# A change to a kernel

A Trainium2 kernel in raw Bass. Each change is traced through the code before it is run; then its result is given, and at the end why.

## The inputs

From the reference program:

~~~python
kernel_name = 'mk_prb_d4_jaxref_r8_4db829'
~~~

The reference program's inputs, by name, type and shape:

~~~text
L0_attn_x: float32 [4, 512, 256]
L0_attn_Wq: float32 [256, 256]
L0_attn_bq: float32 [256]
L0_attn_Wk: float32 [256, 256]
L0_attn_bk: float32 [256]
L0_attn_Wv: float32 [256, 256]
L0_attn_bv: float32 [256]
L0_attn_Wo: float32 [256, 256]
L0_attn_bo: float32 [256]
L0_ffn_w_gate_up: float32 [2048, 256]
L0_ffn_w_proj: float32 [256, 1024]
L1_attn_Wq: float32 [256, 256]
L1_attn_Wk: float32 [256, 256]
L1_attn_Wv: float32 [256, 256]
L1_attn_Wo: float32 [256, 256]
L1_attn_conv_w: float32 [256, 4]
L1_attn_conv_b: float32 [256]
L1_attn_Wig: float32 [256, 256]
L1_attn_b_ig: float32 [256]
L1_attn_Wog: float32 [256, 256]
L1_attn_b_og: float32 [256]
L1_attn_Wg: float32 [16, 256]
L1_attn_b_g: float32 [16]
L1_attn_gn_w: float32 [256]
L1_attn_gn_b: float32 [256]
L1_attn_mn_w: float32 [256]
L1_attn_mn_b: float32 [256]
L1_ffn_input_ids: int32 [4, 128]
L1_ffn_gate_w: float32 [16, 256]
L1_ffn_gate_b: float32 [16]
L1_ffn_W1: float32 [16, 176, 256]
L1_ffn_W3: float32 [16, 176, 256]
L1_ffn_W2: float32 [16, 256, 176]
L1_ffn_Ws1: float32 [176, 256]
L1_ffn_Ws3: float32 [176, 256]
L1_ffn_Ws2: float32 [256, 176]
L2_attn_wq: float32 [256, 256]
L2_attn_wk: float32 [256, 256]
L2_attn_wv: float32 [256, 256]
L2_attn_wo: float32 [256, 256]
L2_ffn_gate_cp: float32 [2033]
L2_ffn_up_cp: float32 [2033]
L2_ffn_down_cp: float32 [2033]
L3_attn_Wq: float32 [256, 256]
L3_attn_bq: float32 [256]
L3_attn_Wk: float32 [256, 256]
L3_attn_bk: float32 [256]
L3_attn_Wv: float32 [256, 256]
L3_attn_bv: float32 [256]
L3_attn_Wo: float32 [256, 256]
L3_attn_bo: float32 [256]
L3_ffn_router_w: float32 [8, 256]
L3_ffn_shared_gate: float32 [176, 256]
L3_ffn_shared_up: float32 [176, 256]
L3_ffn_shared_down: float32 [256, 176]
L3_ffn_w_gate: float32 [8, 176, 256]
L3_ffn_w_up: float32 [8, 176, 256]
L3_ffn_w_down: float32 [8, 256, 176]
~~~

## The kernel

This version passes the check below. Parts that the changes do not touch are left out, as marked.

~~~python
from itertools import product
import numpy as np
import concourse.bass as bass
from concourse import mybir
from concourse.alu_op_type import AluOpType as ALU
ACT = mybir.ActivationFunctionType
AX = mybir.AxisListType
F32 = mybir.dt.float32
F32R = mybir.dt.float32r
BF16 = mybir.dt.bfloat16
I32 = mybir.dt.int32
U32 = mybir.dt.uint32
P = 128
BATCH, T, C = 4, 512, 256
KC = C // P
TT = T // P
NT = BATCH * TT
H, D = 16, 16
G = 4
STACK = 64
# ... lines 21 to 24 left out
HID = 4 * C
UNITS = HID // P
I = 176
E1, CAP = 16, 128
SLOTS = E1 * CAP
E3 = 8
SMALL = 64 + I - P
SHARED = 2 * P + SMALL
MIX = E3 + E3 // 2
# ... lines 34 to 36 left out
B = range(BATCH)
HEADS = (0, 3)
ALL = range(4)
PAIRS = range(2)
def keys(*ranges):
    return list(product(*ranges))
PARTS = {
# ... lines 44 to 57 left out
    "DVE": {
# ... lines 59 to 69 left out
        "cubic": keys(range(4)), "spline_sum": keys(range(4), range(3)),
        "merge_low": keys(PAIRS), "qk2_low": keys(B), "v2_out": keys(B, PAIRS), "top2": keys(B, range(TT)), "weight2": keys(B, range(TT)),
        "vote_a": keys(B), "vote_b": keys(B), "mixed": keys(B, range(MIX)),
    },
    "ACT": {
        "tern_cast": keys(range(12)), "tern_mean": keys(range(12)), "norm": keys(ALL, B, range(TT)), "turned": keys(ALL, B),
        "biased": keys(B, PAIRS), "q_high": keys(HEADS, B, PAIRS), "exp": keys(HEADS, B, range(G), range(TT), PAIRS), "summed": keys(HEADS, B, range(G)),
        "rowed": keys((0, 1, 3), B), "tanh": keys((0, 2), B, range(UNITS)), "high": keys((0, 2), B, range(UNITS)), "square": keys(B, range(UNITS)),
        "proj_out": keys(B, range(TT)), "convd": keys(B, range(KC)), "gate_sig": keys(B, range(4)), "gamma_out": keys(B), "qk_square": keys(B), "norm_root": keys(B),
        "mem_out": keys(B, PAIRS), "group_square": keys(B, PAIRS, PAIRS), "group_root": keys(B, PAIRS, PAIRS), "shared_tanh": keys((1, 3), B, PAIRS),
        "logit_rows": keys(B), "route_exp": keys(B), "route_ln": keys(B), "route_root": keys(B),
# ... lines 81 to 100 left out
DUE = {name: [int(turn) for turn in turns.split()] for name, turns in {
# ... lines 102 to 174 left out
    "vote_a": "583 650 711 780",
    "vote_b": "584 651 716 784",
    "mixed": "607 608 609 610 611 612 614 615 617 619 620 621 652 642 674 673 677 675 680 678 683 681 688 691 717 720 755 754 758 756 760 759 762 761 764 763 787 786 826 827 828 829 835 833 837 834 838 841",
    "tern_cast": "0 1 9 10 13 20 17 21 33 24 27 51",
    "tern_mean": "2 4 14 12 16 22 19 23 37 26 35 52",
    "norm": "6 7 8 5 47 48 40 42 73 74 69 68 87 91 84 89 139 170 179 142 244 238 232 221 329 333 330 336 371 375 369 372 497 498 500 499 509 506 511 514 535 517 521 520 544 565 537 543 568 571 569 567 603 604 598 602 620 622 637 634 668 659 661 674",
    "turned": "11 70 130 185 281 317 339 380 501 529 572 599 621 656 724 789",
    "biased": "629 632 662 677 728 733 791 795",
    "q_high": "18 15 83 76 140 137 192 196 631 636 670 686 732 737 794 800",
    "exp": "60 59 61 62 64 65 67 66 79 78 82 80 85 86 88 90 92 93 97 95 102 99 103 100 108 110 107 106 117 119 118 120 133 134 136 135 152 151 154 155 157 156 164 165 172 175 173 178 182 180 184 181 187 186 188 193 198 197 199 200 201 203 205 204 218 215 219 217 220 222 226 225 227 228 231 230 233 234 237 236 242 241 245 243 248 247 249 250 254 253 257 256 258 260 261 262 267 269 265 271 272 273 274 275 276 280 278 279 283 282 284 285 286 287 288 290 292 291 293 294 298 295 296 299 300 301 304 303 655 654 657 658 663 660 665 664 666 667 671 669 672 673 675 676 680 682 681 684 687 685 688 689 691 690 694 692 696 695 699 698 715 716 713 718 720 719 722 723 727 725 730 731 729 735 736 734 741 738 740 742 744 745 748 747 751 753 754 755 756 757 759 758 761 762 763 764 767 765 768 769 771 770 772 773 774 784 792 776 793 796 801 797 802 799 805 803 813 812 809 810 814 815 817 816 819 820 821 822 824 823 825 826 831 829 830 832 834 833 836 835 841 843 844 846 848 847 852 849 855 853 854 858 860 862 861 863",
    "summed": "71 94 105 121 169 183 195 206 229 240 251 264 277 289 297 306 678 679 693 701 726 739 750 760 775 798 806 818 828 842 856 865",
    "rowed": "126 209 268 312 374 413 427 456 702 766 827 868",
    "tanh": "25 28 36 34 43 45 53 55 72 75 98 111 112 115 125 127 138 141 147 148 159 160 166 168 189 190 211 207 214 235 252 263 505 512 519 516 525 523 528 532 547 542 550 551 555 557 559 563 580 576 585 578 590 587 594 591 601 600 607 610 613 624 617 626",
    "high": "30 31 41 38 46 49 56 63 96 101 109 113 116 122 128 129 145 146 150 153 161 163 174 176 208 202 212 210 224 239 255 270 507 515 524 522 527 526 540 538 548 549 553 554 556 560 561 566 583 577 586 581 592 589 596 593 606 608 611 615 616 625 623 628",
# ... lines 189 to 250 left out
class Turns:
    def __init__(self, parts, due):
        self.order, self.engine, self.count, self.turn = {}, {}, {}, {}
        for engine, table in parts.items():
# ... lines 255 to 266 left out
    def before(self, one, other):
        return self.turn[one] < self.turn[other]
JOINT = {name: joint for joint, names in {
    "route_pe": ("count", "logit_turn"),
    "routed": ("route_b", "route_c", "route_d", "route_e"), "route_act": ("logit_rows", "route_exp", "route_ln", "route_root"),
    "expert_pe": ("expert_turn", "expert_in", "expert_fold", "expert_out"), "expert_dve": ("expert_gated", "expert_folded"),
    "expert_act": ("expert_turned", "expert_silu", "expert_y"),
    "vote_dve": ("vote_a", "vote_b"), "vote_act": ("vote_exp", "comb_out"), "grouped": ("centre", "spread", "scaled", "gate_rows"),
    "group_act": ("group_square", "group_root"), "normed_keys": ("norm_sum", "norm_inv", "admitted"),
    "spline_dve": ("cubic", "spline_sum"), "set_up": ("set_dve", "half"), "attended_x": ("based", "with_xn"), "pool_flow": ("flow_kv", "flow", "weighted"), "pool_clears": ("mean_root", "spare_clear", "clear"), "tern_dve": ("tern_scaled", "split_first"), "tern_act": ("tern_cast", "tern_mean"),
    "qk_norms": ("qk_square", "norm_root"), "proj_pe2": ("merge", "qk2", "v2"), "attend_pe2": ("score2", "probs_turn"), "attend_dve2": ("merge_low", "qk2_low", "v2_out", "top2", "weight2"),
    "attend_act2": ("merge_high", "qk2_out", "exp2", "probs_out"), "proj_pe1": ("proj", "gate", "gamma"), "flow_pe": ("inflow_turn", "mem_turn"), "proj_act1": ("proj_out", "convd", "gate_sig", "gamma_out"),
}.items() for name in names}
# ... lines 280 to 288 left out
TAKEN = {name: [int(bank) for bank in banks] for name, banks in {
# ... lines 290 to 319 left out
    "probs_turn": "7676676767776766",
    "comb_turn": "6766",
    "mix": "402402020240040402024220200402424220022402004224",
}.items()}
FREED = {
    "tern_sum": lambda j: [("tern_mean", (j,))],
    "turn": lambda k, b: [("turned", (k, b))] + [("cut_low", (k, b))] * (k != 1),
    "qk": lambda k, b, i: [("q_high", (k, b, i)), ("q_low", (k, b, i))] if k == 0 else [("biased", (b, i))],
    "vals": lambda k, b, i: [("v_out", (k, b, 2 * i + n)) for n in PAIRS],
    "score": lambda k, b, g, p, qt: [("top", (k, b, g, p, qt))],
    "prob": lambda k, b, g, kt, p: [("exp", (k, b, g, kt, p))],
    "weigh": lambda k, b, g, kt: [("summed", (k, b, g))],
    "back": lambda k, b, g: [("headed", (k, b, g))],
    "rows": lambda k, b: [("rowed", (k, b))],
# ... lines 334 to 360 left out
        self.engine, self.step, self.steps, self.passed = engine, step, 0, {}
    def wait_ge(self, sem, value):
        if value > self.passed.get(id(sem), 0):
            self.engine.wait_ge(sem, value)
            self.passed[id(sem)] = value
    def up(self):
        self.steps += 1
        return self.step, 1
# ... lines 369 to 374 left out
        for engine, order in self.turns.order.items():
# ... lines 376 to 393 left out
    def at(self, name, *key):
        joint, count = self.joint[name, key]
        return self.sem(joint), count
    def done(self, name):
        return self.sem(JOINT.get(name, name)), 1
# ... lines 399 to 404 left out
    def last(self, name, places):
        return max((self.at(name, *key) for key in places), key=lambda wait: wait[1])
# ... lines 407 to 458 left out
        before, n = self.uses(k, b, g)
# ... lines 460 to 473 left out
class Memory:
    def __init__(self, nc):
        self.nc = nc
        sb = self.at
# ... lines 478 to 481 left out
        self.groups, self.earlier, self.ones16 = sb("groups", 17.25, [P, P], BF16), sb("earlier", 17.5, [P, P], BF16), sb("ones16", 17.75, [P, P], BF16)
# ... lines 483 to 491 left out
        self.cut_high, self.cut_low = sb("cut_high", 36, [P, KC, T], F32R), sb("cut_low", 40, [P, KC, T], F32R)
        self.raw, self.turned_raw = sb("raw", 44, [P, KC, T]), [sb(f"turned_raw{i}", 166 + 4 * i, [P, KC, T]) for i in range(2)]
        self.q_high = [sb(f"q_high{i}", 52 + 4 * i, [P, KC, T], F32R) for i in range(2)]
# ... lines 495 to 506 left out
        self.wqk, self.wqk_high = {0: sb("wqk0", 128, [P, KC, 2 * C]), 3: sb("wqk3", 130, [P, KC, 2 * C])}, {0: sb("wqk0_high", 28, [P, KC, 2 * C], F32R), 3: sb("wqk3_high", 178, [P, KC, 2 * C], F32R)}
        self.wv, self.wv_high = {0: sb("wv0", 132, [P, KC, C]), 3: sb("wv3", 184.0625, [P, KC, C + E3])}, {0: sb("wv0_high", 100, [P, KC, C], F32R), 3: sb("wv3_high", 182, [P, KC, C + E3], F32R)}
        self.wqk_low = {0: sb("wqk0_low", 128, [P, KC, 2 * C], F32R), 3: sb("wqk3_low", 130, [P, KC, 2 * C], F32R)}
# ... lines 510 to 512 left out
        self.w_in0, self.w_out0 = sb("w_in0", 140, [P, KC, 2 * HID], F32R), sb("w_out0", 156, [P, UNITS, C], F32R)
        self.hidden = {0: [sb(f"hidden0_{i}", 165 + 2 * i, [P, T]) for i in range(2)], 2: [sb(f"hidden2_{i}", 168 + 2 * i, [P, T]) for i in range(2)]}
        self.h_high = {0: sb("h_high0", 169, [P, UNITS, T], F32R), 2: sb("h_high2", 188, [P, UNITS, T], F32R)}
        self.h_low = {0: sb("h_low0", 185, [P, UNITS, T], F32R), 2: sb("h_low2", 140, [P, UNITS, T], F32R)}
# ... lines 517 to 523 left out
        self.centre = sb("centre", 16.625, [P, P])
# ... lines 525 to 533 left out
        pair = lambda name, kb, shape: [sb(f"{name}{i}", 63 + 48 * i + kb, shape) for i in range(2)]
# ... lines 535 to 540 left out
        for at, n, shape, dt in ((205.25, "z", [P, TT * E1], F32), (205.5, "u", [P, TT * E1], F32), (205.75, "log", [P, TT * E1], F32),
                                 (206, "um1", [P, TT * E1], F32), (206.75, "mean", [P, 2, TT * H], F32), (207.25, "var", [P, 2, TT * H], F32),
                                 (42.25, "top", [P, TT, 8], F32), (42.375, "top_at", [P, TT, 8], U32), (42.5, "expert", [P, TT, 2], F32), (42.53125, "weight", [P, TT, 2], F32),
                                 (42.5625, "position", [P, TT, 2], F32), (42.59375, "fits", [P, TT, 2], F32), (42.625, "slots", [P, TT, 2], I32), (42.65625, "total", [P, TT], F32),
                                 (42.6875, "onehot", [P, TT, 2, E1], F32), (43.1875, "prod", [P, TT, 2, E1], F32), (19.84375, "load", [P, TT, E1], BF16), (43.9375, "loads", [P, E1], F32)):
# ... lines 546 to 557 left out
        self.w_in2, self.w_out2 = [sb(f"w_in2_{n}", 44 + 16 * i, [P, KC, 2 * HID], F32R) for i, n in enumerate(("high", "low"))], [sb(f"w_out2_{n}", 112 + 8 * i, [P, UNITS, C], F32R) for i, n in enumerate(("high", "low"))]
        self.gathered = [sb(f"gathered{i}", 172 + 8 * i, [P, 2 * TT, C]) for i in range(2)]
        self.raw2, self.merged = sb("raw2", 100, [P, 4, KC, C]), [[sb(f"merged{i}_{n}", at, [P, KC, C], F32R) for n, at in enumerate(places)] for i, places in enumerate(((156, 158), (160, 128)))]
        self.qk2, self.v2 = [[sb(f"qk2_{i}_{n}", 84 + 8 * i + 4 * n, [P, KC, T], F32R) for n in range(2)] for i in range(2)], [sb(f"v2_{i}", 76 + 4 * i, [P, TT, C]) for i in range(2)]
# ... lines 562 to 570 stand in the diff
            at += 0.25
        self.combT = sb("combT", 205, [E3, T], BF16)
    def at(self, name, kb, shape, dt=F32):
        return self.nc.alloc_sbuf_tensor_at(name, shape, dt, offset=16512 + int(kb * 1024))
    def turned(self, b):
        return self.xnT[b % 2]
    def high(self, k, b):
        return (self.xnT_high[b % 2] if k == 3 else self.cut_high)[:, :, :]
# ... lines 579 to 581 left out
    for wait in waits:
        engine.wait_ge(*wait)
def tensor_program(nc, s, m, bank):
    pe, at, mm, turn = s.pe, s.at, nc.tensor.matmul, nc.tensor.transpose
    def products(out, pairs, start=True, stop=True):
        for n, (lhsT, rhs) in enumerate(pairs):
            made = mm(out, lhsT, rhs, start=start and n == 0, stop=stop and n == len(pairs) - 1)
        return made
    def three(x, w):
        return [(x[0], w[0]), (x[1], w[0]), (x[0], w[1])]
    def tern_sum(j):
        to = bank("tern_sum", j)
        pe.wait_ge(*at("tern_cast", j))
        pe.wait_ge(*s.cast_landed())
        mm(to[:, 0, :], m.groups[:, :], m.tern[j % 3]["mag"][:, :], start=True, stop=True).then_inc(*s.done("tern_sum"))
    def turn_x(k, b):
        to = bank("turn", k, b)
        pe.wait_ge(*at("set_dve", 0))
        pe.wait_ge(*s.last("norm", [(k, b, tt) for tt in range(TT)]))
        for kc in range(KC):
            for tt in range(TT):
                made = turn(to[:, kc, tt * P:(tt + 1) * P], m.normal(k, b)[:, tt, kc * P:(kc + 1) * P], m.ident)
# ... lines 604 to 616 stand in the diff
        pe.wait_ge(*at("cut_low", k, b))
        pe.wait_ge(*at("split_high", k // 3))
        pe.wait_ge(*(at("split_low", 1) if k else at("split_first")))
        for n in PAIRS:
            tok = slice((2 * i + n) * P, (2 * i + n + 1) * P)
            pairs = [pair for kc in range(KC) for pair in three([x[:, kc, tok] for x in (m.high(k, b), m.cut_low)], [w[:, kc, :] for w in (m.wv_high[k], m.wv_low[k])])]
# ... lines 623 to 625 left out
        for part in PAIRS:
# ... lines 627 to 631 left out
        to = bank("score", k, b, g, p, qt)
# ... lines 633 to 641 left out
        to = bank("prob", k, b, g, kt, p)
# ... lines 643 to 648 left out
    def weigh(k, b, g, kt):
        to = bank("weigh", k, b, g, kt)
        pe.wait_ge(*at("v_out", k, b, kt))
        for p in PAIRS:
            pe.wait_ge(*(at("causal", b, g, kt, p) if k == 0 else at("exp", k, b, g, kt, p)))
# ... lines 654 to 658 left out
    def back(k, b, g):
        to = bank("back", k, b, g)
        pe.wait_ge(*at("summed", k, b, g))
# ... lines 662 to 664 left out
    def rows(k, b):
        to = bank("rows", k, b)
        if k == 1:
            pe.wait_ge(*s.last("scaled", [(b, half, 1) for half in PAIRS]))
# ... lines 669 to 671 left out
        for kc in range(KC):
# ... lines 673 to 675 left out
    def out(k, b, i):
        to = bank("out", k, b, i)
        if k == 1:
            pe.wait_ge(*s.loaded("rest1"))
        if k == 2:
# ... lines 681 to 687 stand in the diff
                products(to[:, cols], [(m.probsT[:, kt, tok], m.v2[b % 2][:, kt, :]) for kt in range(TT)], stop=False)
            if k == 3:
                if n == 0:
                    pe.wait_ge(*s.experts3_landed())
                    pe.wait_ge(*s.last("mix_comb", [(b, j) for j in range(MIX)]))
# ... lines 693 to 700 left out
            if k != 2:
                if n == 0:
                    if k != 1:
                        pe.wait_ge(*s.loaded(f"wo{k}"))
# ... lines 705 to 725 stand in the diff
        pe.wait_ge(*s.last("low", [(0, b, j) for j in range(UNITS)]))
        pe.wait_ge(*s.last("tern_out", [(j,) for j in range(8, 12)]))
        for n in PAIRS:
            tok = slice((2 * i + n) * P, (2 * i + n + 1) * P)
            made = products(to[:, n * C:(n + 1) * C], [(h[:, j, tok], m.w_out0[:, j, :]) for h in (m.h_high[0], m.h_low[0]) for j in range(UNITS)])
        made.then_inc(*s.done("down"))
    def mean(b):
        to = bank("mean", b)
        pe.wait_ge(*at("sum", b, UNITS - 1))
# ... lines 735 to 737 left out
    def proj(b, tt):
        to = bank("proj", b, tt)
        pe.wait_ge(*at("turned", 1, b))
        pe.wait_ge(*s.loaded("front1"))
        xT = [m.turned(b)[:, kc, tt * P:(tt + 1) * P] for kc in range(KC)]
        products(to[:, 0, :], [(xT[kc], m.wqk1[:, kc, :]) for kc in range(KC)])
        products(to[:, 1, 0:C], [(xT[kc], m.wv1[:, kc, :]) for kc in range(KC)]).then_inc(*s.done("proj"))
    def gate(b, n):
        to = bank("gate", b, n)
# ... lines 747 to 749 left out
        products(to[:, :], [(m.wgates[:, kc, n * P:(n + 1) * P], m.conv[b % 2][:, kc, :]) for kc in range(KC)]).then_inc(*s.done("gate"))
    def gamma(b):
        to = bank("gamma", b)
# ... lines 753 to 755 left out
        for mc in range(KC):
# ... lines 757 to 759 left out
        to = bank("inflow_turn", b)
        pe.wait_ge(*at("flow", b))
        for kc in range(KC):
# ... lines 763 to 766 left out
        to = bank("mem_turn", b, half)
# ... lines 768 to 775 left out
    def shared(k, b, c):
        to = bank("shared", k, b, c)
# ... lines 778 to 784 left out
        for part, cols in enumerate(((slice(0, P), slice(P, 2 * P)), (slice(2 * P, SHARED),))[c]):
            if k == 1:
                pairs = [(m.shared_in[1][:, kc, cols], m.turned(b)[:, kc, :]) for kc in range(KC)]
            else:
                pairs = [pair for kc in range(KC) for pair in three([m.shared_high[:, kc, cols], m.shared_low[:, kc, cols]], [m.high(3, b)[:, kc, :], m.cut_low[:, kc, :]])]
# ... lines 790 to 792 left out
        to = bank("count", b)
# ... lines 794 to 799 left out
        to = bank("logit_turn", b)
# ... lines 801 to 805 left out
        to = bank("expert_turn", e)
        pe.wait_ge(*s.slot_landed(e))
        for kc in range(KC):
            made = turn(to[:, kc * P:(kc + 1) * P], m.tokens[e % RING][:, kc * P:(kc + 1) * P], m.ident)
        made.then_inc(*s.done("expert_turn"))
    def expert_in(e):
        to = bank("expert_in", e)
        pe.wait_ge(*at("expert_turned", e))
        products(to[:, 0, 0:2 * I], [(m.tokensT[e % 2][:, kc, :], m.expert_in[e % RING][:, kc * 2 * I:(kc + 1) * 2 * I]) for kc in range(KC)]).then_inc(*s.done("expert_in"))
    def expert_fold(e):
        to = bank("expert_fold", e)
        pe.wait_ge(*at("expert_gated", e))
        for c, (c0, n_rows) in enumerate(((0, P), (P, I - P))):
            made = turn(to[0:n_rows, c * P:(c + 1) * P], m.expert_h[e % 2][:, c0:c0 + n_rows], m.ident)
        made.then_inc(*s.done("expert_fold"))
    def expert_out(e):
        to = bank("expert_out", e)
        pe.wait_ge(*at("expert_folded", e))
        products(to[:, 0:C], [(m.expert_hT[e % 2][:, c, :], m.expert_out[e % RING][:, c, :]) for c in PAIRS]).then_inc(*s.done("expert_out"))
    def spline(c, n):
        to = bank("spline", c, n)
# ... lines 827 to 830 left out
    def merge(i):
        to = bank("merge", i)
        pe.wait_ge(*s.loaded("qkv2"))
        for mc in range(KC):
            made = products(to[:, mc * C:(mc + 1) * C], [(m.raw2[:, 2 * i, kc, mc * P:(mc + 1) * P], m.raw2[:, 2 * i + 1, kc, :]) for kc in range(KC)])
# ... lines 836 to 847 stand in the diff
        pe.wait_ge(*at("cut_low", 2, b))
        pe.wait_ge(*at("merge_high", 1))
        pe.wait_ge(*at("merge_low", 1))
        for n in PAIRS:
            tok = slice((2 * i + n) * P, (2 * i + n + 1) * P)
            pairs = [pair for kc in range(KC) for pair in three([x[:, kc, tok] for x in (m.cut_high, m.cut_low)], [w[:, kc, :] for w in m.merged[1]])]
            made = products(to[:, n * C:(n + 1) * C], pairs)
        made.then_inc(*s.done("v2"))
    def score2(b, qt):
        to = bank("score2", b, qt)
        pe.wait_ge(*at("qk2_out", b))
        pe.wait_ge(*at("qk2_low", b))
        pairs = [pair for kc in range(KC) for pair in three([q[:, kc, qt * P:(qt + 1) * P] for q in m.qk2[b % 2]], [x[:, kc, :] for x in (m.cut_high, m.cut_low)])]
        products(to[:, :], pairs).then_inc(*s.done("score2"))
    def probs_turn(b, qt):
        to = bank("probs_turn", b, qt)
# ... lines 864 to 866 left out
        made.then_inc(*s.done("probs_turn"))
    def comb_turn(b):
        to = bank("comb_turn", b)
        pe.wait_ge(*at("vote_b", b))
        for tt in range(TT):
            made = turn(to[0:E3, tt * P:(tt + 1) * P], m.mix["comb"][:, tt, :], m.ident)
        made.then_inc(*s.done("comb_turn"))
    def mix(b, j):
        to = bank("mix", b, j)
        pe.wait_ge(*at("turned", 3, b))
# ... lines 877 to 883 stand in the diff
             "count": count, "logit_turn": logit_turn, "expert_turn": expert_turn, "expert_in": expert_in, "expert_fold": expert_fold, "expert_out": expert_out, "spline": spline,
             "merge": merge, "qk2": qk2, "v2": v2, "score2": score2, "probs_turn": probs_turn, "comb_turn": comb_turn, "mix": mix}
    for name, key in s.run("PE"):
        parts[name](*key)
def vector_program(nc, s, m, bank):
    dve, at, V = s.dve, s.at, nc.vector
# ... lines 890 to 896 left out
    def split_first():
        dve.wait_ge(*at("split_high", 0))
        V.tensor_tensor(m.wqk_low[0][:, :, :], m.wqk[0][:, :, :], m.wqk_high[0][:, :, :].bitcast(F32), ALU.subtract).then_inc(*dve.up())
        V.tensor_tensor(m.wv_low[0][:, :, :], m.wv[0][:, :, :], m.wv_high[0][:, :, :].bitcast(F32), ALU.subtract).then_inc(*s.done("split_first"))
    def tern_scaled(j):
        t = m.tern[j % 3]
        dve.wait_ge(*at("tern_mean", j))
# ... lines 904 to 937 left out
    def cut_low(k, b):
        to = bank("turn", k, b)
# ... lines 940 to 948 left out
        V.tensor_tensor(m.cut_low[:, :, :], to[:, :, :], m.high(k, b).bitcast(F32), ALU.subtract).then_inc(*s.done("cut_low"))
    def rope(b, i):
        raw, to = m.raw, m.turned_raw[i]
        dve.wait_ge(*at("biased", b, i))
        dve.wait_ge(*s.loaded("small3"))
        if b == 0:
            dve.wait_ge(*s.last("low", [(2, BATCH - 1, j) for j in range(UNITS)]))
# ... lines 956 to 966 left out
    def q_low(k, b, i):
        dve.wait_ge(*at("q_high", k, b, i))
        low_, high_ = m.q_low[k][i], m.q_high[i]
        if k == 0:
# ... lines 971 to 974 left out
            for mc in range(KC):
                V.scalar_tensor_tensor(low_[:, mc, :], to[:, mc, :], m.bias_qk[k][:, KC * i + mc:KC * i + mc + 1], high_[:, mc, :].bitcast(F32),
                                       ALU.add, ALU.subtract).then_inc(*(s.done("q_low") if mc else dve.up()))
        else:
            V.tensor_tensor(low_[:, :, :], m.turned_raw[i][:, :, :], high_[:, :, :].bitcast(F32), ALU.subtract).then_inc(*s.done("q_low"))
    def v_out(k, b, tt):
        to = bank("vals", k, b, tt // 2)[:, tt % 2, :]
# ... lines 982 to 985 left out
            dve.wait_ge(*at("weigh", k, b - 2, G - 1, tt))
# ... lines 987 to 993 stand in the diff
    def top(k, b, g, p, qt):
        to = bank("score", k, b, g, p, qt)
# ... lines 996 to 1001 left out
    def shift(k, b, g):
        dve.wait_ge(*s.last("top", [(k, b, g, p, qt) for p in PAIRS for qt in range(TT)]))
        top_ = m.max[:, g % 2, :, :, :].rearrange("p h c t -> p h (c t)")
        cols = m.minus_max[k][g % 2][:, :].rearrange("p (h i n) -> p h i n", h=2, i=2)
        if 4 * b + g >= 2:
            dve.wait_ge(*s.max_kept(k, *((b, g - 2) if g >= 2 else (b - 1, g + 2))))
        V.tensor_reduce(cols[:, :, 0], top_.unsqueeze(3), AX.X, ALU.max, negate=True).then_inc(*dve.up())
        dve.wait_ge(*dve.own())
        V.tensor_tensor(cols[:, :, 1], top_, cols[:, :, 0].bitcast(F32), ALU.add).then_inc(*dve.up())
        dve.wait_ge(*dve.own())
        V.transpose(m.max_rows[k][g % 2][:, :].bitcast(F32), m.minus_max[k][g % 2][:, :].bitcast(F32)).then_inc(*s.done("shift"))
    def headed(k, b, g):
        to, inv = bank("back", k, b, g), m.inv_sum[:, g % 2, :]
        cols = to[:, :].rearrange("p (n r) -> p n r", r=32)
# ... lines 1016 to 1020 left out
        V.reciprocal(inv, cols[:, :, D]).then_inc(*dve.up())
# ... lines 1022 to 1027 left out
        to = bank("out", k, b, i)
# ... lines 1029 to 1037 left out
        to = bank("down", b, i)
# ... lines 1039 to 1048 left out
        to, h = bank("unit", k, b, j), m.hidden[k][j % 2]
# ... lines 1050 to 1054 left out
        to = bank("mean", b)
# ... lines 1056 to 1068 left out
        to, src = m.conv[b % 2], m.turned(b)
# ... lines 1070 to 1093 left out
        to, gate_ = bank("inflow_turn", b), m.gates[b % 2][:, 0:KC, :]
# ... lines 1095 to 1106 left out
    def group_views(b, half_):
        part = slice(2 * half_, 2 * half_ + 2)
        grouped = lambda t: t[b % 2][:, part, :].rearrange("p t (h d) -> p (t h) d", d=D)
        small = lambda n: m.r[n][:, b % 2, 2 * half_ * H:(2 * half_ + 2) * H]
        return part, grouped, small
    def centre(b, half_):
        part, grouped, small = group_views(b, half_)
# ... lines 1114 to 1121 left out
    def spread(b, half_, last):
        part, grouped, small = group_views(b, half_)
# ... lines 1124 to 1131 left out
    def scaled(b, half_, last):
        part, grouped, small = group_views(b, half_)
# ... lines 1134 to 1137 left out
    def gate_rows(b):
# ... lines 1139 to 1142 left out
        V.tensor_tensor(rows_, rows_, m.gates[b % 2][:, KC:2 * KC, :], ALU.mult).then_inc(*s.done("gate_rows"))
    def shared_out(k, b, c):
        to, n_rows = bank("shared", k, b, c), (P, I - P)[c]
        h, up = m.shared_h[k][b % 2][0:n_rows, c, :], to[STACK:SMALL, 0, :] if c else to[:, 1, :]
# ... lines 1147 to 1153 left out
    pairs = lambda ap: ap.rearrange("p t k -> p (t k)")
# ... lines 1155 to 1207 left out
        to, r = bank("count", b), m.r
# ... lines 1209 to 1237 left out
        to, h = bank("expert_in", e), m.expert_h[e % 2][:, :]
# ... lines 1239 to 1241 left out
        to = bank("expert_fold", e)
# ... lines 1243 to 1266 left out
        to, step, raw = bank("spline", c, n), m.spline_step[(3 * c + n) % 2], m.spline_raw[(3 * c + n) % 4]
# ... lines 1268 to 1282 left out
        to = bank("merge", i)
# ... lines 1284 to 1286 left out
        to = bank("qk2", b)
# ... lines 1288 to 1290 left out
        to = bank("v2", b, i)
# ... lines 1292 to 1298 left out
        to, top_ = bank("score2", b, qt), m.top2[:, b % 2, qt:qt + 1]
# ... lines 1300 to 1311 left out
    wide = lambda ap: ap.unsqueeze(2).to_broadcast([P, TT, E3])
    def vote_a(b):
        r, votes = m.mix, m.votes[:, b % 2, :, :]
# ... lines 1315 to 1320 left out
    def vote_b(b):
# ... lines 1322 to 1335 left out
        V.tensor_copy(r["at"][:, :, :], r["top_at"][:, :, 0:2]).then_inc(*dve.up())
# ... lines 1337 to 1347 left out
        to, h = bank("mix", b, j), m.mix_h[j % 2][:, :]
# ... lines 1349 to 1352 left out
    parts = {"set_dve": set_dve, "split_first": split_first, "tern_scaled": tern_scaled, "half": half, "stat": stat, "cut_low": cut_low, "v_out": v_out,
# ... lines 1354 to 1360 left out
def scalar_program(nc, s, m, bank):
    act, at, A = s.act, s.at, nc.scalar
    def tern_cast(j):
# ... lines 1364 to 1369 left out
    def tern_mean(j):
        act.wait_ge(*at("tern_sum", j))
        A.activation(m.tern[j % 3]["scale"][:, :], bank("tern_sum", j)[:, 0, :], ACT.Abs, scale=1.0 / 64).then_inc(*s.done("tern_mean"))
    def norm(k, b, tt):
# ... lines 1374 to 1382 left out
        A.activation(m.normal(k, b)[:, tt, :], m.x[:, b * TT + tt, :], ACT.Identity, bias=m.shift[:, i, tt:tt + 1], scale=m.rstd[:, i, tt:tt + 1]).then_inc(*s.done("norm"))
    def turned(k, b):
        to = bank("turn", k, b)
        act.wait_ge(*at("turn", k, b))
# ... lines 1387 to 1399 left out
        if k in (0, 2) and b > 0:
            act.wait_ge(*s.last("unit", [(k, b - 1, j) for j in range(UNITS)]))
# ... lines 1402 to 1404 left out
        if k == 2 and b == 0:
# ... lines 1406 to 1409 left out
            act.wait_ge(*s.last("rowed", [(1, b2) for b2 in B]))
# ... lines 1411 to 1413 left out
            act.wait_ge(*s.last("qk", [(3, b - 2, i) for i in PAIRS]))
            act.wait_ge(*s.last("shared", [(3, b - 2, c) for c in PAIRS]))
        if k == 1:
            A.copy(m.turned(b)[:, :, :], to[:, :, :]).then_inc(*s.done("turned"))
# ... lines 1418 to 1428 stand in the diff
        if n == 1:
            act.wait_ge(*s.last("combine", [(b, tt) for b in B for tt in range(TT)]))
        if n == 2:
            A.copy(m.shared_high[:, :, :], m.shared_in[3][:, :, :]).then_inc(*s.done("split_high"))
            return
        A.copy(m.wqk_high[k][:, :, :], m.wqk[k][:, :, :]).then_inc(*act.up())
        A.copy(m.wv_high[k][:, :, :], m.wv[k][:, :, :]).then_inc(*s.done("split_high"))
    def biased(b, i):
        to = bank("qk", 3, b, i)
        act.wait_ge(*at("qk", 3, b, i))
        act.wait_ge(*s.loaded("bias3"))
        if b == 0:
            act.wait_ge(*s.last("unit", [(2, BATCH - 1, j) for j in range(UNITS)]))
        if (b, i) > (0, 0):
            act.wait_ge(*at("rope", *((b, 0) if i else (b - 1, 1))))
        for mc in range(KC):
            A.activation(m.raw[:, mc, :], to[:, mc, :], ACT.Identity, bias=m.bias_qk[3][:, KC * i + mc:KC * i + mc + 1]).then_inc(*(s.done("biased") if mc else act.up()))
    def q_high(k, b, i):
# ... lines 1447 to 1449 left out
        if k == 3:
            act.wait_ge(*at("rope", b, i))
            if b == 0:
                act.wait_ge(*s.last("unit", [(2, BATCH - 1, j) for j in range(UNITS)]))
            A.copy(m.q_high[i][:, :, :], m.turned_raw[i][:, :, :]).then_inc(*s.done("q_high"))
            return
        to = bank("qk", k, b, i)
        act.wait_ge(*at("qk", k, b, i))
        act.wait_ge(*s.loaded("bias0"))
        for mc in range(KC):
            A.activation(m.q_high[i][:, mc, :], to[:, mc, :], ACT.Identity, bias=m.bias_qk[k][:, KC * i + mc:KC * i + mc + 1]).then_inc(*(s.done("q_high") if mc else act.up()))
    def exp(k, b, g, kt, p):
        to, q0 = bank("prob", k, b, g, kt, p), kt * P if k == 0 else 0
# ... lines 1463 to 1473 left out
    def summed(k, b, g):
        to = bank("weigh", k, b, g, 0)
# ... lines 1476 to 1479 left out
    def rowed(k, b):
        to = bank("rows", k, b)
# ... lines 1482 to 1492 left out
    def tanh(k, b, j):
        to = bank("unit", k, b, j)
# ... lines 1495 to 1502 left out
    def high(k, b, j):
        act.wait_ge(*at("gated", k, b, j))
        if b > 0:
            act.wait_ge(*(s.last("down", [(b - 1, i) for i in PAIRS]) if k == 0 else s.last("out", [(2, b - 1, i) for i in PAIRS])))
        A.copy(m.h_high[k][:, j, :], m.hidden[k][j % 2][:, :]).then_inc(*s.done("high"))
    def square(b, j):
# ... lines 1509 to 1522 left out
        to = bank("proj", b, tt)
# ... lines 1524 to 1532 left out
        A.activation(c, c, ACT.Silu, bias=m.conv_b[:, kc:kc + 1]).then_inc(*s.done("convd"))
    def gate_sig(b, n):
        to = bank("gate", b, n)
# ... lines 1536 to 1542 left out
        to = bank("gamma", b)
# ... lines 1544 to 1565 left out
    def group_square(b, half_, last):
        part = slice(2 * half_, 2 * half_ + 2)
# ... lines 1568 to 1656 left out
    def qk2_out(b):
# ... lines 1658 to 1663 left out
        A.copy(m.qk2[b % 2][0][:, :, :], to[:, :, :]).then_inc(*s.done("qk2_out"))
    def exp2(b, qt):
        to = bank("score2", b, qt)
        act.wait_ge(*at("top2", b, qt))
        if b > 0:
            act.wait_ge(*at("probs_turn", b - 1, qt))
# ... lines 1670 to 1672 left out
    def probs_out(b, qt):
        to = bank("probs_turn", b, qt)
        act.wait_ge(*at("probs_turn", b, qt))
# ... lines 1676 to 1679 left out
        A.copy(m.probsT[:, :, qt * P:(qt + 1) * P], to[:, :].rearrange("p (k q) -> p k q", k=TT)).then_inc(*s.done("probs_out"))
    def vote_exp(b):
        act.wait_ge(*at("vote_a", b))
        A.activation(m.mix["soft"][:, :, :], m.mix["soft"][:, :, :], ACT.Exp).then_inc(*s.done("vote_exp"))
    def comb_out(b):
# ... lines 1685 to 1688 left out
        A.copy(m.combT[:, :], to[0:E3, :]).then_inc(*s.done("comb_out"))
    def mix_tanh(b, j):
        to = bank("mix", b, j)
        act.wait_ge(*at("mix", b, j))
        if (b, j) >= (0, 2):
            act.wait_ge(*at("mixed", *((b, j - 2) if j >= 2 else (b - 1, MIX + j - 2))))
        A.activation(m.mix_t[j % 2][:, :], to[:, 0, :], ACT.Tanh, scale=0.5).then_inc(*s.done("mix_tanh"))
    parts = {"tern_cast": tern_cast, "tern_mean": tern_mean, "norm": norm, "turned": turned, "split_high": split_high, "biased": biased, "q_high": q_high, "exp": exp, "summed": summed, "rowed": rowed, "tanh": tanh, "high": high, "square": square,
             "proj_out": proj_out, "convd": convd, "gate_sig": gate_sig, "gamma_out": gamma_out, "qk_square": qk_square, "norm_root": norm_root, "mem_out": mem_out,
             "group_square": group_square, "group_root": group_root, "shared_tanh": shared_tanh, "logit_rows": logit_rows, "route_exp": route_exp, "route_ln": route_ln, "route_root": route_root,
             "expert_turned": expert_turned, "expert_silu": expert_silu, "expert_y": expert_y, "spline_high": spline_high, "merge_high": merge_high, "qk2_out": qk2_out, "exp2": exp2,
             "probs_out": probs_out, "vote_exp": vote_exp, "comb_out": comb_out, "mix_tanh": mix_tanh}
    for name, key in s.run("ACT"):
        parts[name](*key)
def gpsimd_program(nc, s, m, d, inbox, outbox, kept, kept_max):
    pool, at, Q = s.pool, s.at, nc.gpsimd
    def cast0():
        for name, tile_ in (("groups", m.groups), ("halves", m.ident16), ("mask_qk", m.mask_qk), ("earlier", m.earlier)):
            Q.dma_start(tile_[tuple([slice(None)] * len(tile_.shape))], d[name]).then_inc(*s.cast_landing())
    def split_low(n):
        pool.wait_ge(*at("split_high", n))
        for w, high, low_ in ((m.shared_in[3], m.shared_high, m.shared_low),) if n == 2 else ((m.wqk[3], m.wqk_high[3], m.wqk_low[3]), (m.wv[3], m.wv_high[3], m.wv_low[3])):
            Q.tensor_tensor(low_[:, :, :], w[:, :, :], high[:, :, :].bitcast(F32), ALU.subtract).then_inc(*(pool.up() if w.shape[2] == 2 * C else s.done("split_low")))
    def bring(k, b, g):
# ... lines 1713 to 1721 left out
        elif k == 3:
            pool.wait_ge(*s.last("unit", [(2, BATCH - 1, j) for j in range(UNITS)]))
# ... lines 1724 to 1750 left out
    def low(k, b, j):
# ... lines 1752 to 1799 left out
    def flow(b):
        grouped = m.inflow[b % 2][:, :, :].rearrange("p t (h d) -> p (t h) d", d=D)
# ... lines 1802 to 1824 left out
    def spline_low(c, n):
# ... lines 1826 to 1828 left out
        part = slice(c * width, (c + 1) * width) if n == 2 else slice(n * HID + c * width, n * HID + (c + 1) * width)
        high, to = (w[:, :, part] for w in (m.w_out2 if n == 2 else m.w_in2))
# ... lines 1831 to 1839 left out
    parts = {"cast0": cast0, "split_low": split_low, "bring": bring, "max_bring": max_bring, "tern_out": tern_out, "root": root, "based": based, "with_xn": with_xn, "low": low,
# ... lines 1841 to 1844 left out
def sync_program(nc, s, m, d, out, inbox, outbox, comb, kept, kept_max):
# ... lines 1846 to 1952 left out
    def spline_load(c):
# ... lines 1954 to 1961 left out
        part = slice(c * T, (c + 1) * T)
# ... lines 1963 to 1983 left out
    def keep(k, b, i, h):
# ... lines 1985 to 1990 left out
        high, low = (w[:, h, :] if k == 0 else w[STACK * h:STACK * h + STACK, :, :] for w in (m.q_high[i], m.q_low[k][i]))
# ... lines 1992 to 1996 left out
    parts = {"load": load, "tern_load": tern_load, "expert_load": expert_load, "fetch": fetch, "store_y": store_y, "spline_load": spline_load,
# ... lines 1998 to 2026 left out
def constants():
# ... lines 2028 to 2034 left out
    high = (bits & np.uint32(0xFFFFF000)).view(np.float32)
# ... lines 2036 to 2048 left out
    pair = np.arange(2 * T).reshape(TT, P, 2).transpose(1, 0, 2)
# ... lines 2050 to 2154 left out
~~~

## The check

Each version is built for the chip and then run in the instruction-level simulator with its race detector on. The run must end, and the outputs must be finite and agree with the reference within bounds. A version can fail by a data race, a semaphore race, a deadlock, NaN or inf, wrong values, a read of memory that it has not written, or a refusal by the build. The simulator fills memory that was never written with NaN and refuses most reads of bytes that still belong to an earlier tile. The race detector takes semaphore waits and drains, with what follows from them, as order. Queue order serves between TensorE's matmuls and transposes, except in the row-tile case below; on another engine it does not order a compute instruction's write after an earlier compute instruction's read, whatever the distance. It also counts as data races, when nothing orders them, two engines on one PSUM bank and 32-partition quadrant, reads included; two matmuls from different row tiles of one tiling mode into one bank and quadrant; and two Pool instructions in which different Q7 cores both read or both write the same 16 partitions, the cores being counted from each operand's start partition. A wait on an engine's compute instruction covers its earlier compute instructions. Most reads of SBUF or PSUM bytes last written under another tensor's name are refused, padding included.

## Change 1, to the kernel above

~~~diff
--- before.py
+++ after.py
@@ -562,9 +562,9 @@
         self.probs2 = [sb(f"probs2_{i}", (100, 102, 162, 204)[i], [P, T]) for i in range(4)]
         self.probsT = sb("probsT", 104, [P, TT, T])
         self.w16_in, self.w16_out = sb("w16_in", 140.0625, [P, KC, 2 * MIX * P], BF16), sb("w16_out", 152.0625, [P, MIX, C], BF16)
-        self.x16 = sb("x16", 100, [P, KC, T], BF16)
+        self.x16 = [sb(f"x16_{i}", 100 + 2 * i, [P, KC, T], BF16) for i in range(2)]
         self.mix_t, self.mix_h = [sb(f"mix_t{i}", 186.125 + 2 * i, [P, T]) for i in range(2)], [sb(f"mix_h{i}", (134, 202.125)[i], [P, T]) for i in range(2)]
-        self.h16, self.votes = sb("h16", 190.125, [P, MIX, T], BF16), sb("votes", 102, [P, 2, TT, E3])
+        self.h16, self.votes = sb("h16", 190.125, [P, MIX, T], BF16), sb("votes", 204.25, [P, 2, TT, E3])
         at, self.mix = 206, {}
         for n, shape, dt in (("total", [P, TT], F32), ("soft", [P, TT, E3], F32), ("comb", [P, TT, E3], F32), ("top", [P, TT, 8], F32), ("top_at", [P, TT, 8], U32), ("at", [P, TT, 2], F32), ("hot", [P, 2, TT, E3], F32)):
             self.mix[n] = sb("mix_" + n, at, shape, dt)
@@ -604,13 +604,14 @@
         made.then_inc(*s.done("turn"))
     def qk(k, b, i):
         to = bank("qk", k, b, i)
-        pe.wait_ge(*at("cut_low", k, b))
+        pe.wait_ge(*at("turned", k, b))
         pe.wait_ge(*at("split_high", k // 3))
         pe.wait_ge(*(at("split_low", 1) if k else at("split_first")))
         for mc in range(KC):
             cols = slice(i * C + mc * P, i * C + (mc + 1) * P)
-            pairs = [pair for kc in range(KC) for pair in three([w[:, kc, cols] for w in (m.wqk_high[k], m.wqk_low[k])], [x[:, kc, :] for x in (m.high(k, b), m.cut_low)])]
-            made = products(to[:, mc, :], pairs)
+            products(to[:, mc, :], [(w[:, kc, cols], m.high(k, b)[:, kc, :]) for w in (m.wqk_high[k], m.wqk_low[k]) for kc in range(KC)], stop=False)
+            pe.wait_ge(*at("cut_low", k, b))
+            made = products(to[:, mc, :], [(m.wqk_high[k][:, kc, cols], m.cut_low[:, kc, :]) for kc in range(KC)], start=False)
         made.then_inc(*s.done("qk"))
     def vals(k, b, i):
         to = bank("vals", k, b, i)
@@ -681,7 +682,7 @@
             pe.wait_ge(*s.last("v2_out", [(b, half) for half in PAIRS]))
             pe.wait_ge(*s.last("probs_out", [(b, 2 * i + n) for n in PAIRS]))
             pe.wait_ge(*s.last("spline_low", [(chunk, 2) for chunk in range(4)]))
-            pe.wait_ge(*s.last("low", [(2, b, j) for j in range(UNITS)]))
+            pe.wait_ge(*s.last("high", [(2, b, j) for j in range(UNITS)]))
         for n in PAIRS:
             tok, cols = slice((2 * i + n) * P, (2 * i + n + 1) * P), slice(n * C, (n + 1) * C)
             if k == 2:
@@ -705,21 +706,25 @@
                     pe.wait_ge(*(at("gate_rows", b) if k == 1 else at("rowed", k, b)))
                 made = products(to[:, cols], [(m.rowsT[k][:, kc, tok], m.wo[k][:, kc, :]) for kc in range(KC)], start=k == 0)
             if k == 2:
-                terms = ((m.h_high[2], m.w_out2[0]), (m.h_low[2], m.w_out2[0]), (m.h_high[2], m.w_out2[1]))
-                made = products(to[:, cols], [(h[:, j, tok], w[:, j, :]) for h, w in terms for j in range(UNITS)], start=False)
+                products(to[:, cols], [(m.h_high[2][:, j, tok], w[:, j, :]) for w in m.w_out2 for j in range(UNITS)], start=False, stop=False)
+                if n == 0:
+                    pe.wait_ge(*s.last("low", [(2, b, j) for j in range(UNITS)]))
+                made = products(to[:, cols], [(m.h_low[2][:, j, tok], m.w_out2[0][:, j, :]) for j in range(UNITS)], start=False)
         made.then_inc(*s.done("out"))
     def unit(k, b, j):
         to = bank("unit", k, b, j)
-        pe.wait_ge(*at("cut_low", k, b))
+        pe.wait_ge(*at("turned", k, b))
         if k == 0:
             pe.wait_ge(*s.last("tern_out", [(chunk + j // 4,) for chunk in (0, 2, 4, 6)]))
-            terms = ((m.w_in0, m.cut_high), (m.w_in0, m.cut_low))
+            wide = (m.w_in0,)
         else:
             pe.wait_ge(*s.last("spline_low", [(j // 2, n) for n in PAIRS]))
-            terms = ((m.w_in2[0], m.cut_high), (m.w_in2[1], m.cut_high), (m.w_in2[0], m.cut_low))
+            wide = m.w_in2
         for part in PAIRS:
             c0 = part * HID + j * P
-            made = products(to[:, part, :], [(w[:, kc, c0:c0 + P], xT[:, kc, :]) for w, xT in terms for kc in range(KC)])
+            products(to[:, part, :], [(w[:, kc, c0:c0 + P], m.cut_high[:, kc, :]) for w in wide for kc in range(KC)], stop=False)
+            pe.wait_ge(*at("cut_low", k, b))
+            made = products(to[:, part, :], [(wide[0][:, kc, c0:c0 + P], m.cut_low[:, kc, :]) for kc in range(KC)], start=False)
         made.then_inc(*s.done("unit"))
     def down(b, i):
         to = bank("down", b, i)
@@ -836,12 +841,14 @@
         made.then_inc(*s.done("merge"))
     def qk2(b):
         to = bank("qk2", b)
-        pe.wait_ge(*at("cut_low", 2, b))
+        pe.wait_ge(*at("turned", 2, b))
         pe.wait_ge(*at("merge_high", 0))
         pe.wait_ge(*at("merge_low", 0))
         for mc in range(KC):
-            pairs = [pair for kc in range(KC) for pair in three([w[:, kc, mc * P:(mc + 1) * P] for w in m.merged[0]], [x[:, kc, :] for x in (m.cut_high, m.cut_low)])]
-            made = products(to[:, mc, :], pairs)
+            cols = slice(mc * P, (mc + 1) * P)
+            products(to[:, mc, :], [(w[:, kc, cols], m.cut_high[:, kc, :]) for w in m.merged[0] for kc in range(KC)], stop=False)
+            pe.wait_ge(*at("cut_low", 2, b))
+            made = products(to[:, mc, :], [(m.merged[0][0][:, kc, cols], m.cut_low[:, kc, :]) for kc in range(KC)], start=False)
         made.then_inc(*s.done("qk2"))
     def v2(b, i):
         to = bank("v2", b, i)
@@ -877,7 +884,7 @@
         pe.wait_ge(*s.experts3_landed())
         for part in PAIRS:
             c0 = (part * MIX + j) * P
-            made = products(to[:, part, :], [(m.w16_in[:, kc, c0:c0 + P], m.x16[:, kc, :]) for kc in range(KC)])
+            made = products(to[:, part, :], [(m.w16_in[:, kc, c0:c0 + P], m.x16[b % 2][:, kc, :]) for kc in range(KC)])
         made.then_inc(*s.done("mix"))
     parts = {"tern_sum": tern_sum, "turn": turn_x, "qk": qk, "vals": vals, "score": score, "prob": prob, "weigh": weigh, "back": back, "rows": rows, "out": out,
              "unit": unit, "down": down, "mean": mean, "proj": proj, "gate": gate, "gamma": gamma, "inflow_turn": inflow_turn, "mem_turn": mem_turn, "shared": shared,
@@ -987,7 +994,7 @@
         V.tensor_tensor(m.v[b % 2][:, tt, :, 0:D], heads(to[:, 0:C]), heads(m.bias[k][:, 0, :]), ALU.add).then_inc(*(s.done("v_out") if k == 0 else dve.up()))
         if k == 3:
             if b == 0:
-                dve.wait_ge(*at("probs_turn", BATCH - 1, 1))
+                dve.wait_ge(*at("probs_turn", BATCH - 1, 3))
             if b >= 2:
                 dve.wait_ge(*at("vote_a", b - 2))
             V.tensor_copy(m.votes[:, b % 2, tt, :], to[:, C:C + E3]).then_inc(*s.done("v_out"))
@@ -1418,11 +1425,11 @@
             return
         A.copy(m.high(k, b), to[:, :, :]).then_inc(*(act.up() if k == 3 else s.done("turned")))
         if k == 3:
-            if b > 0:
-                act.wait_ge(*s.last("mix", [(b - 1, j) for j in range(MIX)]))
+            if b >= 2:
+                act.wait_ge(*s.last("mix", [(b - 2, j) for j in range(MIX)]))
             else:
-                act.wait_ge(*at("probs_turn", BATCH - 1, 0))
-            A.copy(m.x16[:, :, :], to[:, :, :]).then_inc(*s.done("turned"))
+                act.wait_ge(*at("probs_turn", BATCH - 1, b))
+            A.copy(m.x16[b % 2][:, :, :], to[:, :, :]).then_inc(*s.done("turned"))
     def split_high(n):
         k = (0, 3, 3)[n]
         act.wait_ge(*s.loaded(("qkv0", "qkv3", "shared3")[n]))
~~~

### Trace

Step 1. Hunks in order.
- `Memory`: `x16` becomes two [P,2,512] BF16 tensors at 100 and 102 KiB; `votes` moves from 102 to 204.25.
- `qk`: the first wait is `turned`; high products come first, then a `cut_low` wait, then low products.
- `out`, k=2: the early wait is `high`, with the `low` wait before the `h_low` products.
- `unit` and `qk2`: same split as `qk`.
- `mix`: reads `x16[b % 2]`.
- `v_out`, k=3, b=0: waits for `probs_turn(3,3)` instead of `(3,1)`.
- `turned`, k=3: b=0,1 wait `probs_turn(3,b)`; b=2,3 wait `mix(b-2, all)`.

Step 2. Bytes of the moved tensors. `x16_0` is 2·512·2 = 2048 B, 100..102. `x16_1` is 102..104. `votes` is 2·4·8·4 = 256 B, 204.25..204.5. Printed tenants of 100..104 are `wv0_high` (100..102), `raw2` (100..108), `probs2_0` (100..102) and `probs2_1` (102..104). `probsT` starts at 104 and is not touched. Near 204.25: `probs2_3` is 204..206, `mix_h1` ends at 202.125+2 = 204.125, `h_high2` spans 188..204, `combT` starts at 205, and `z` at 205.25. Only `probs2_3` overlaps `votes` among the printed ones. Lines 495 to 506 and 517 to 540 are partly left out, so other tenants are not visible there.

Step 3. Does `x16_1` overwrite a live `probs2_1`? `exp2(b,qt)` waits on `probs_turn(b-1, qt)`, so buffer qt belongs to query tile qt. The last reader of `probs2_1` is `probs_turn(3,1)`. `turned(3,1)` waits `at("probs_turn", BATCH - 1, b)` with b=1, exactly that reader. With b=0 it is `probs_turn(3,0)` for `probs2_0`, as before. `raw2` is read by `merge`, which feeds `qk2` through `merge_high`, hence ahead of every softmax. Closed for the printed tenants.

Step 4. Does `x16` get overwritten under `mix`? Trip b=0 writes buffer 0, and b=1 writes buffer 1. Trip b=2 writes buffer 0 after `s.last("mix", [(0, j)...])`, all 12 units. Trip b=3 writes buffer 1 after `mix(1, *)`. `mix(b, j)` waits `at("turned", 3, b)`, and that increment sits on the `x16` copy itself. Reader and writer use the same `b % 2`.

Step 5. `votes` against `probs2_3`. The first write is `v_out(3,0,tt)`, now after `probs_turn(3,3)`, the last reader of that buffer. The later writes keep the `vote_a(b-2)` wait on slot b%2. Every slice is rewritten under the name `votes` before `vote_a` reads it. `comb_out` writes 205 to 206, away from 204.5.

Step 6. Could the stronger `probs_turn(3,3)` wait close a cycle on DVE? `v_out(3,0)` needs `vals(3,0)`, which needs `cut_low(3,0)`. That writes the single `m.cut_low`, which `score2(3,3)` also reads, so PE must have run `score2(3,3)` before `vals(3,0)`. What remains is `top2(3,3)` and `weight2(3,3)` on DVE, `exp2(3,3)` on ACT and `probs_turn(3,3)` on PE. Their turns are left out. The ACT numbers give a hint: `turned(2,3)` is 599, `turned(3,0)` is 621, `biased(3,0,0)` is 629, and the unclaimed numbers 605, 609, 612, 614, 618, 619 leave room for `qk2_out` and four `exp2` ahead of 621. Nothing printed places `top2(3,3)` or `weight2(3,3)` after `v_out(3,0)`. No cycle is shown, though it is not fully excluded.

Step 7. `qk` with early high products. `m.high(k,b)` is written by ACT's `A.copy(m.high(k, b), ...)`; for k=0 that copy signals `turned`, and for k=3 the following `x16` copy signals and covers the earlier one. Weights: `split_high`, and `split_low` or `split_first`, are still waited at the top. The group is w_high·x_high, w_low·x_high (4 matmuls, start on the first, `stop=False`), then 2 matmuls with `start=False`, the last with stop. That is 6 products, the same as `three` gave over two kc. For mc=1 the `cut_low` wait is already passed and is elided by `passed`. Each mc has its own 512-column region, one bank, so the start flag does not clear the other mc's bits.

Step 8. While PE runs the high part, DVE's `cut_low` is reading the turn banks. Can `qk`, `unit` or `qk2` land on those banks? `FREED["turn"]` lists both `turned` and `cut_low` for k != 1, so if the new tenant follows a turn in the same bank, `bank(...)` waits for `cut_low`. The body of that helper is left out, but its table does not rest on the removed wait.

Step 9. `unit`. For k=0, `wide = (m.w_in0,)`: 2 high products plus 2 low. For k=2, `wide = m.w_in2`: 4 high plus 2 low with `wide[0]`. The old terms were the same. Weight waits on `tern_out` and `spline_low` stand. Does the overwrite of `cut_high` stay ordered after DVE's read of it in `cut_low(k,b-1)`? `turned` waits `unit(k,b-1, all)`, and each unit's final matmul follows the `cut_low` wait, so the DVE read is covered.

Step 10. `qk2`. `m.merged[0]` is [high, low]; both times cut_high is 4 products, then high times cut_low is 2. `merge_high` and `merge_low` are waited first. `v2` still waits `cut_low` at its top. The sum is unchanged but for order, and PSUM accumulates fp32.

Step 11. `out` for k=2. Order: probs products with start, 16 high products over the two `w_out2` halves, then 8 `h_low` products closing. `high(2,b,*)` is waited before the first `h_high` read, and `spline_low(chunk,2)` before `w_out2`. The `low` wait stands under `n == 0`, before the first `h_low` read; n=1 comes later on the same queue. The n=1 start clears the bank's bits after n=0 has completed its group, which leaves its data. `high(2,b+1)` still waits `out(2,b)`, which follows `low`, so Pool's reads of `h_high` stay ordered.

Step 12. What did the removed `mix(b-1, *)` wait carry transitively? It made `turned(3,b)`, and DVE's `cut_low(3,b)` behind it, follow earlier PE work. `cut_low(3,b)` overwrites `m.cut_low`, read by `qk`, `vals` and `shared` of b-1; its own waits are in lines 940 to 948, left out. The same holds for `comb` and `comb_turn(b-1)`, whose waits are in left-out `vote_b` lines. For the high copy, the mix wait of the same trip stood after it and did not protect it. No printed write depended solely on the lost wait.

Step 13. Semaphores: each part still raises its own count once, in the same engine order; no increments were added. Waits became exact counts of single-engine semaphores, so no mixing arises.

Step 14. Weighing. No fault follows from the printed lines. The riskiest new access is the first `votes` write at 204.25 over `probs2_3`, closed by `dve.wait_ge(*at("probs_turn", BATCH - 1, 3))`; next is `x16_1` over `probs2_1`, closed by the `b`-indexed wait. A residual risk is a hidden tenant or a lost transitive order, which could appear as a race. The forecast is a pass.

Verdict before the run: it passes the check (chance of passing: 77 in 100).

### Result

The version passed the check.

## Why change 1 passed

A near version failed with a data race:

~~~text
PsumBankConflict: PSUM bank conflict (core 0): DVE READ(pair0) and the earlier Activation READ(pair0) both use PSUM bank 0, partitions 0-31, and nothing orders them: the earlier instruction is Activation instruction #699 and engine DVE is only synchronized with Activation instructions through #698.
Prior Instruction I-11761 : ACT TensorCopy out=[dt.bfloat16@x16_299_set:[[1024, 128], [1, 1024]]] in=[dt.float32@pair0_set:[[1024, 128], [1, 1024]]]  update:S[vote_act]++1
[cut]
~~~

From that version to this one (the hunks that bear on the fault; 10 others are left out):

~~~diff
--- before.py
+++ after.py
@@ -273,5 +272,5 @@
     "expert_pe": ("expert_turn", "expert_in", "expert_fold", "expert_out"), "expert_dve": ("expert_gated", "expert_folded"),
     "expert_act": ("expert_turned", "expert_silu", "expert_y"),
-    "vote_dve": ("vote_a", "vote_b"), "vote_act": ("vote_exp", "comb_out", "rounded"), "grouped": ("centre", "spread", "scaled", "gate_rows"),
+    "vote_dve": ("vote_a", "vote_b"), "vote_act": ("vote_exp", "comb_out"), "grouped": ("centre", "spread", "scaled", "gate_rows"),
     "group_act": ("group_square", "group_root"), "normed_keys": ("norm_sum", "norm_inv", "admitted"),
     "spline_dve": ("cubic", "spline_sum"), "set_up": ("set_dve", "half"), "attended_x": ("based", "with_xn"), "pool_flow": ("flow_kv", "flow", "weighted"), "pool_clears": ("mean_root", "spare_clear", "clear"), "tern_dve": ("tern_scaled", "split_first"), "tern_act": ("tern_cast", "tern_mean"),
@@ -325,5 +324,5 @@
 FREED = {
     "tern_sum": lambda j: [("tern_mean", (j,))],
-    "turn": lambda k, b: [("turned", (k, b))] + [("cut_low", (k, b))] * (k != 1) + [("rounded", (b,))] * (k == 3),
+    "turn": lambda k, b: [("turned", (k, b))] + [("cut_low", (k, b))] * (k != 1),
     "qk": lambda k, b, i: [("q_high", (k, b, i)), ("q_low", (k, b, i))] if k == 0 else [("biased", (b, i))],
     "vals": lambda k, b, i: [("v_out", (k, b, 2 * i + n)) for n in PAIRS],
@@ -1418,13 +1424,11 @@
             A.copy(m.turned(b)[:, :, :], to[:, :, :]).then_inc(*s.done("turned"))
             return
-        A.copy(m.high(k, b), to[:, :, :]).then_inc(*s.done("turned"))
-    def rounded(b):
-        to = bank("turn", 3, b)
-        act.wait_ge(*at("turn", 3, b))
-        if b > 0:
-            act.wait_ge(*s.last("mix", [(b - 1, j) for j in range(MIX)]))
-        else:
-            act.wait_ge(*at("probs_turn", BATCH - 1, 0))
-        A.copy(m.x16[:, :, :], to[:, :, :]).then_inc(*s.done("rounded"))
+        A.copy(m.high(k, b), to[:, :, :]).then_inc(*(act.up() if k == 3 else s.done("turned")))
+        if k == 3:
+            if b >= 2:
+                act.wait_ge(*s.last("mix", [(b - 2, j) for j in range(MIX)]))
+            else:
+                act.wait_ge(*at("probs_turn", BATCH - 1, b))
+            A.copy(m.x16[b % 2][:, :, :], to[:, :, :]).then_inc(*s.done("turned"))
     def split_high(n):
         k = (0, 3, 3)[n]
~~~

The change adds an early start for TensorE on `turned`, and for k=3 that count has to cover two ACT reads of one PSUM pair. The easiest place to break is in `turned`. The high copy carries only `act.up()`, and the second read ends with `A.copy(m.x16[b % 2][:, :, :], to[:, :, :]).then_inc(*s.done("turned"))`. Anything that waits for `turned(3, b)` therefore comes after both reads.

The near version put `s.done("turned")` on the high copy and moved the x16 copy into `rounded`, counted on `vote_act`. Its message names that copy, `x16_299`, as Activation #699, with DVE synchronized only through #698. DVE's read of `pair0` is likely the `cut_low` subtraction of `to[:, :, :]`. Its wait lines are left out, and #698 is likely the high copy. Adding `rounded` to `FREED["turn"]` guarded the reuse of the bank, not two readers of the same tenant.

The rule comes from the stated check and the message: two engines on one PSUM bank and 32-partition quadrant race, reads included. The Trainium skill's PSUM page measures the same collision between ScalarE and VectorE reads on trn2.

The double `x16` lets that signal stay late at lower cost, since for b >= 2 the copy now waits for `mix(b - 2)` rather than `mix(b - 1)`, and for b = 1 for `probs_turn(3, 1)` rather than `mix(0)`.

The trace in hindsight. The forecast was right. Steps 2 to 5 carried it by closing the moved buffers, with sums that recount: 2048 B per `x16`, 256 B for `votes`, 12 units of `mix`.

Step 7 noted that for k=3 "the following `x16` copy signals and covers the earlier one", but only for TensorE's operand. No step asked whether DVE's read of the turn bank meets ACT's second read, and step 14 ranked `votes` as riskiest instead.

Step 6 rested on left-out turns: numbers called unclaimed may belong to unprinted rows. Steps 2, 8 and 12 also leaned on left-out lines. The pass settles their doubts for this check: hidden tenants of 100 to 104 and 204.25, the possible cycle, and the lost transitive order.

To carry over. When a part reads one PSUM bank twice and its completion count is moved or split, check that the count other engines wait for sits on the last read; a list that guards reuse of the bank does not keep two readers of the same contents apart.
